# A change to a kernel

A Trainium2 kernel in raw Bass. Each change is traced through the code before it is run; then its result is given, and at the end why.

## The inputs

From the reference program:

~~~python
kernel_name = 'mk_gnn_preln_d2_gnn_r16_a24de4'
~~~

The reference program's inputs, by name, type and shape:

~~~text
x: float32 [6250, 256]
src: int32 [100000]
dst: int32 [100000]
L0_gnn_W0_self: float32 [256, 256]
L0_gnn_W0_neigh: float32 [256, 256]
L0_gnn_b0: float32 [256]
L0_gnn_W1_self: float32 [256, 256]
L0_gnn_W1_neigh: float32 [256, 256]
L0_gnn_b1: float32 [256]
L0_gnn_W2_self: float32 [256, 256]
L0_gnn_W2_neigh: float32 [256, 256]
L0_gnn_b2: float32 [256]
L1_gnn_Wq: float32 [256, 256]
L1_gnn_bq: float32 [256]
L1_gnn_Wk: float32 [256, 256]
L1_gnn_bk: float32 [256]
L1_gnn_Wv: float32 [256, 256]
L1_gnn_bv: float32 [256]
L1_gnn_Wo: float32 [256, 256]
L1_gnn_bo: float32 [256]
L1_gnn_W1: float32 [256, 512]
L1_gnn_b1: float32 [512]
L1_gnn_W2: float32 [512, 256]
L1_gnn_b2: float32 [256]
L1_gnn_bn1_g: float32 [256]
L1_gnn_bn1_b: float32 [256]
L1_gnn_bn2_g: float32 [256]
L1_gnn_bn2_b: float32 [256]
~~~

## The kernel

This version passes the check below. Parts that the changes do not touch are left out, as marked.

~~~python
from contextlib import ExitStack
import concourse.bass as bass
from concourse import mybir
P = 128
ALU = mybir.AluOpType
ACT = mybir.ActivationFunctionType
AX = mybir.AxisListType
F32 = mybir.dt.float32
BF16 = mybir.dt.bfloat16
I32 = mybir.dt.int32
BIG = 1.0e30
EPS = 1e-5
SLOPE = 0.2
HEADS = 8
BJ = 4
BE = P * BJ
SLOTS = 7
AHEAD = 4
CHUNKS = 14
def gnn_kernel(nc, x, src, dst, sage_w, sage_b, Wq, bq, Wk, bk, Wv, bv, Wo, bo, W1, b1, W2, b2,
               bn1_g, bn1_b, bn2_g, bn2_b, out):
    N, D = x.shape
    E = src.shape[0]
    DF = W1.shape[1]
    C = D // HEADS
    KD, KF = D // P, DF // P
    NT = -(-N // P)
    NP = NT * P
    NL = N - (NT - 1) * P
    NB = -(-E // BE)
    EP = NB * BE
    VS = D + HEADS
    AUX = 2 * HEADS + 1
    CB = NB // CHUNKS
    CE = CB * BE
    CP = CHUNKS * HEADS
    COLS = NB * BJ
    BT = 4
    BN = BT * P
    BATCHES = NT // BT
    GO = 7
    ROUNDS = NB // SLOTS
    assert NB % SLOTS == 0 and NB % CHUNKS == 0 and KD == 2 and CP <= P
    assert NT % GO == 0 and BATCHES % 2 == 0 and NT - BATCHES * BT == 1
    def dram(name, shape, dt=F32):
        return nc.dram_tensor(name, shape, dt, kind="Internal").ap()
    tables = [dram(f"h_table{i}", (NP, D)) for i in range(3)]
    x1_dram = dram("x1_dram", (NT, P, D))
    hln_dram = dram("hln_dram", (NT, P, D))
    vs_table = dram("vs_table", (NP, VS))
    v_edges = dram("v_edges", (NB, P, BJ * D))
    dst_ext = dram("dst_ext", (1, EP + 2), I32)
    src_ext = dram("src_ext", (1, EP), I32)
    with ExitStack() as ctx:
        def sb(name, shape, dt=F32):
            return ctx.enter_context(nc.sbuf_tensor(name, shape, dt))
        def ps(name, shape):
            return ctx.enter_context(nc.psum_tensor(name, shape, F32))
        def sem(name):
            return ctx.enter_context(nc.semaphore(name))
        hN_words, ring_words = NT * D, SLOTS * BJ * VS
        T = CE + 2
        arena_words = 4 * T + T // 2 + 2 * COLS * HEADS
        arena = sb("arena", [P, arena_words])
        o_late = 2 * T
        h_nodes = arena[:, 0:hN_words].rearrange("p (t d) -> p t d", d=D)
        o_ring = hN_words
        ring = arena[:, o_ring:o_ring + ring_words].rearrange("p (s w) -> p s w", w=VS)
        o_w = o_ring + ring_words
        w_sage = arena[:, o_w:o_w + 3 * 2 * KD * D].rearrange("p (l k d) -> p l k d", l=3, k=2 * KD)
        o_q = o_w + 3 * 2 * KD * D
        w_qkv = arena[:, o_q:o_q + KD * 3 * D].rearrange("p (k d) -> p k d", k=KD)
        x_rows_o = o_q + KD * 3 * D
        dst_b = arena[:, 0:SLOTS * BE].bitcast(I32).rearrange("p (s e) -> p s e", e=BE)
        alpha_t = arena[0:CP, 0:CE]
        fwd_t = arena[0:CP, T:T + CE]
        bwd_t = arena[0:CP, 2 * T:2 * T + CE]
# ... lines 78 to 84 stand in the diff
        aux_e = arena[:, 0:COLS * AUX].rearrange("p (k a) -> p k a", a=AUX)
        assert COLS * AUX <= 2 * T and x_rows_o + 7 * D <= o_se and ring_words <= 2 * COLS * HEADS
        h_cols = arena[:, o_late:o_late + hN_words].rearrange("p (t f n) -> p t f n", f=KD, n=P)
        v_ring = arena[:, o_se:o_se + SLOTS * BJ * (D + AUX)].rearrange("p (s w) -> p s w", w=D + AUX)
        o_f1 = o_late + hN_words
        f1 = arena[:, o_f1:o_f1 + 2 * KF * BN].rearrange("p (i m n) -> p i m n", i=2, m=KF)
        sums = arena[:, COLS * AUX:COLS * AUX + D + AUX]
        assert o_f1 + 2 * KF * BN <= o_se and COLS * AUX + D + AUX <= o_late
        o_late_w = o_se + SLOTS * BJ * (D + AUX)
        w_o = arena[:, o_late_w:o_late_w + KD * D].rearrange("p (k d) -> p k d", k=KD)
        w_1 = arena[:, o_late_w + KD * D:o_late_w + KD * (D + DF)].rearrange("p (k d) -> p k d", k=KD)
        w_2 = arena[:, o_late_w + KD * (D + DF):o_late_w + KD * (D + DF) + KF * D].rearrange("p (k d) -> p k d", k=KF)
        assert o_late_w + KD * (D + DF) + KF * D <= arena_words
        b_sage = sb("b_sage", [1, 3, D])
        b_qkv = arena[:, x_rows_o:x_rows_o + 3 * D]
        hln = arena[:, x_rows_o + 3 * D:x_rows_o + 4 * D]
        lhs_q = arena[:, x_rows_o + 4 * D:x_rows_o + 5 * D].rearrange("p (k n) -> p k n", n=P)
        cols = sb("cols", [P, 5 * KD + KF + KD])
        ident = sb("ident", [P, P])
        iota_n = sb("iota_n", [P, P])
        part = sb("part", [P, 1])
        tile_base = sb("tile_base", [P, NT])
        node_id = sb("node_id", [P, NT])
        iota_t = sb("iota_t", [P, P])
        zero_l = sb("zero_l", [P, P], BF16)
        zero_r = sb("zero_r", [P, D + AUX], BF16)
        ones_row = sb("ones_row", [1, P])
        src_e = sb("src_e", [P, COLS + SLOTS * BJ], I32)
        dst_i = sb("dst_i", [P, COLS], I32)
        dst_e = sb("dst_e", [P, COLS])
        idx = sb("idx", [P, 2, SLOTS * BJ], I32)
        onehot = sb("onehot", [P, BJ, P])
        s_node = sb("s_node", [P, NT, HEADS])
        tile_block = sb("tile_block", [1, NT + 1], I32)
        need = sb("need", [1, NB + SLOTS], I32)
        NI = NB + SLOTS
        blocks_c = arena[:, o_se:o_se + NI]
        cmp_c = arena[:, o_se + NI:o_se + 2 * NI]
        starts_c, count_c, ones_c = (arena[:, o_se + 2 * NI + i:o_se + 2 * NI + i + 1] for i in range(3))
        need_f = arena[0:1, o_se + 3 * NI:o_se + 4 * NI]
        pads = arena[0:1, o_se + 4 * NI:o_se + 4 * NI + 3 * BE].bitcast(I32).rearrange("a (i e) -> a i e", e=BE)
        tiles3 = sb("tiles3", [P, 3 * D])
        mean, h_self, x_tile = (tiles3[:, i * D:(i + 1) * D] for i in range(3))
        lhs = sb("lhs", [P, 2 * KD, P])
        qk = sb("qk", [P, 2 * D])
        vs_tile = sb("vs_tile", [P, VS])
        small = sb("small", [P, 64])
        bn6 = sb("bn6", [P, KD, NT, 6])
        bn2 = sb("bn2", [P, NT, 2])
        rstd = sb("rstd", [P, NT])
        shift = sb("shift", [P, NT])
        crow = tiles3[0:1, 0:6 * CP].rearrange("a (k q) -> a k q", k=6)
        ccol = sb("ccol", [P, 8])
        banks = ps("banks", [P, 8, 512])
        agg, dense, dense2, aux_ps = (banks[:, i, :] for i in (0, 2, 3, 4))
        tp, tp_q = (banks[:, i, :].rearrange("p (k n) -> p k n", n=P) for i in (1, 5))
        qk_ps = banks[:, 6, :]
        col_of, at = {}, 0
        for name, v, k in (("bo", bo, KD), ("g1", bn1_g, KD), ("b1n", bn1_b, KD), ("g2", bn2_g, KD),
                           ("b2n", bn2_b, KD), ("b2", b2, KD), ("b1", b1, KF)):
            col_of[name] = (at, k, v)
            at += k
        def col(name, k):
            return cols[:, col_of[name][0] + k:col_of[name][0] + k + 1]
        const_in = sem("const_in")
        ext_in = sem("ext_in")
        edges_in = sem("edges_in")
        pads_made = sem("pads_made")
        passed = sem("passed")
        consts_made = sem("consts_made")
        ident_made = sem("ident_made")
        walk_made = sem("walk_made")
        walk_turned = sem("walk_turned")
        block = ctx.enter_context(nc.Block())
        def wait(eng, semaphore, value):
            if not isinstance(value, int) or value > 0:
                eng.wait_ge(semaphore, value)
        def first_and_rest(eng, n, body):
            body(0)
            with eng.Fori(1, n) as t:
                body(t)
        def pipeline(eng, n, depth, step):
            for t in range(depth):
                step(t)
            with eng.Fori(depth, n) as t:
# ... lines 170 to 172 left out
        def there(t):
            return not isinstance(t, int) or 0 <= t < NT
# ... lines 175 to 188 left out
        def setup_sync(sp):
# ... lines 190 to 202 left out
            sp.dma_start(src_e[:, 0:COLS].rearrange("p (b j) -> p b j", j=BJ),
                         src_ext[0:1, :].rearrange("a (b p j) -> (a p) b j", p=P, j=BJ)).then_inc(edges_in, 16)
            for to, of in setup_dmas:
                sp.dma_start(to, of).then_inc(const_in, 16)
        def setup_gpsimd(pool):
# ... lines 208 to 211 left out
            pool.iota(part[:], [[0, 1]], 0, 1, allow_small_or_imprecise_dtypes=True).then_inc(consts_made, 1)
# ... lines 213 to 216 left out
            pool.memset(src_e[:, COLS:], 0).then_inc(consts_made, 1)
# ... lines 218 to 223 left out
        def setup_vector(dve):
            dve.wait_ge(consts_made, NCONST)
            dve.tensor_scalar(ident[:], iota_n[:], part[:, 0:1], None, ALU.is_equal).then_inc(ident_made, 1)
        def walk_tables_vector(dve):
# ... lines 228 to 230 left out
            def link(ins):
                step[0] += 1
                ins.then_inc(walk_made, 1)
                dve.wait_ge(walk_made, step[0])
            link(dve.tensor_copy(dst_e[:], dst_i[:]))
            dve.wait_ge(walk_turned, 1)
            link(dve.tensor_scalar(cmp_c[0:TC, 0:NB], banks[0:TC, 7, 0:NB], starts_c[0:TC], None, ALU.is_lt))
            link(dve.tensor_reduce(count_c[0:TC], cmp_c[0:TC, 0:NB], AX.X, ALU.add))
            link(dve.tensor_scalar(count_c[0:TC], count_c[0:TC], -1.0, 0.0, ALU.add, ALU.max))
            link(dve.tensor_scalar(cmp_c[0:NT], blocks_c[0:NT], count_c[0:NT], None, ALU.is_ge))
            dve.wait_ge(walk_turned, 2)
            link(dve.tensor_copy(tile_block[:], banks[0:1, 6, 0:TC]))
            dve.wait_ge(walk_turned, 3)
            link(dve.tensor_tensor(need_f, banks[0:1, 5, 0:NI], blocks_c[0:1], ALU.add))
            link(dve.tensor_scalar(need_f, need_f, float(BJ), float(BJ), ALU.mult, ALU.add))
# ... lines 246 to 248 left out
        def walk_tables_tensor(pe):
# ... lines 250 to 253 left out
            pe.matmul(banks[0:TC, 7, 0:NB], ones_row[0:1, 0:TC], dst_e[0:1, 0:COLS:BJ], start=True, stop=True).then_inc(walk_turned, 1)
# ... lines 255 to 276 left out
        def norm_x_vector(dve):
            dve.memset(h_nodes[:, NT - 1, :], 0.0).then_inc(pad_zero, 1)
            def fold(g):
# ... lines 280 to 283 left out
                dve.scalar_tensor_tensor(shift[:, t0:t1], bn2[:, t0:t1, 0], -1.0, rstd[:, t0:t1],
                                         ALU.mult, ALU.mult).then_inc(ln_fold, 1)
            for g, (t0, t1) in enumerate(ln_groups):
# ... lines 287 to 293 left out
                dve.tensor_scalar(rstd[:, t0:t1], bn2[:, t0:t1, 1], EPS, None, ALU.add).then_inc(ln_var, 1)
# ... lines 295 to 313 left out
        TOTAL = dict(staged=ROUNDS + 1, slots_free=AHEAD + NB, rows_ready=NB, onehot_used=BJ * PAIRS,
                     onehot_made=BJ * PAIRS, base_moved=NT, agg_done=NT, deg=2 * NT, mean_made=NT, self_made=NT,
                     turned=NT, lhs_made=NT, out_done=NT, h_made=NT, stored=16 * NT, landed=16 * BJ * ROUNDS)
# ... lines 317 to 322 left out
        def gathers(pool, w, table, width, may_fill):
# ... lines 324 to 341 left out
            first_and_rest(pool, ROUNDS // 2, rounds)
        def pairs_of(eng, i):
            return eng.value_load(need[0:1, bass.ds(i, 1)], min_val=0, max_val=BJ * (NB + NT + 1))
        def relay(sp, w):
            sp.sem_inc(W["slots_free"], AHEAD)
            with sp.Fori(0, ROUNDS) as i:
# ... lines 348 to 356 left out
        def base_and_span(dve, w, t):
            b0, b1 = span(dve, t)
            if w > 0 or not isinstance(t, int) or t > 0:
                dve.wait_ge(W["onehot_made"], since("onehot_made", w, (b0 + t) * BJ))
            dve.tensor_scalar(iota_t[:], iota_n[:], tile_base[:, bass.ds(t, 1)], None, ALU.add).then_inc(W["base_moved"], 1)
            return b0, b1
        def onehots(dve, w, t, b0, b1, behind_first=None):
# ... lines 364 to 370 left out
            if behind_first is None:
                with dve.Fori(b0, b1 + 1) as b:
                    of_block(b)
            else:
                of_block(b0)
                behind_first()
                with dve.If(b0 < b1):
                    with dve.Fori(b0 + 1, b1 + 1) as b:
# ... lines 379 to 388 left out
        def sage_tensor(pe, l):
# ... lines 390 to 394 left out
            def sums(t):
# ... lines 396 to 398 left out
                with pe.Fori(b0, b1 + 1) as b:
# ... lines 400 to 436 left out
            if l < 2:
                first_and_rest(pe, NT, step)
            else:
                pipeline(pe, NT, 4, last_layer_step)
        def sage_vector(dve, l):
            def means(t):
# ... lines 443 to 448 left out
                dve.tensor_scalar(mean[:], agg[:, 0:D], small[:, 1:2], None, ALU.mult).then_inc(W["mean_made"], 1)
            def residual(t):
                dve.wait_ge(x_in, 16 * t + 16)
                dve.wait_ge(W["out_done"], since("out_done", l, t + 1))
                dve.tensor_tensor(h_nodes[:, t, :], dense[:, 0:D], x_tile[:], ALU.add).then_inc(W["h_made"], 1)
# ... lines 454 to 460 left out
                dve.tensor_scalar(var_eps, mean_var[:, 1:2], EPS, None, ALU.add).then_inc(Q["var"], 1)
# ... lines 462 to 477 left out
            if l < 2:
                first_and_rest(dve, NT, step)
            else:
                pipeline(dve, NT, 5, last_layer_step)
        def sage_scalar(act, l):
            to = (tables[l + 1].rearrange("(t p) d -> t p d", p=P) if l < 2 else x1_dram)
# ... lines 484 to 490 left out
            def store(t):
                act.wait_ge(W["h_made"], since("h_made", l, t + 1))
                act.dma_start(to[t], h_nodes[:, t, :]).then_inc(W["stored"], 16)
# ... lines 494 to 500 left out
            def x_load(t):
                wait(act, W["h_made"], since("h_made", l, t))
                if isinstance(t, int) and t == NT - 1:
# ... lines 504 to 525 left out
            if l < 2:
                first_and_rest(act, NT, step)
# ... lines 528 to 534 left out
        def norm_fold_vector(dve, t):
# ... lines 536 to 540 left out
            dve.scalar_tensor_tensor(shift1, mean_var[:, 0:1], -1.0, scale1, ALU.mult, ALU.mult).then_inc(Q["fold"], 1)
# ... lines 542 to 574 left out
        def project_vector(dve, t):
            dve.wait_ge(Q["out_done"], t + 1)
            dve.tensor_tensor(qk[:], qk_ps, b_qkv[:, 0:2 * D], ALU.add).then_inc(Q["step"], 1)
            wait(dve, Q["vs_out"], 16 * t)
            dve.tensor_tensor(vs_tile[:, 0:D], dense2[:, 0:D], b_qkv[:, 2 * D:3 * D], ALU.add).then_inc(Q["taken"], 1)
            dve.wait_ge(Q["step"], t * 4 + 1)
            dve.tensor_tensor(qk[:, 0:D], qk[:, 0:D], qk[:, D:2 * D], ALU.mult).then_inc(Q["step"], 1)
            dve.wait_ge(Q["step"], t * 4 + 2)
            dve.tensor_reduce(small[:, 8:8 + HEADS], qk[:, 0:D].rearrange("p (h c) -> p h c", h=HEADS), AX.X,
                              ALU.add).then_inc(Q["step"], 1)
            dve.wait_ge(Q["step"], t * 4 + 3)
            dve.tensor_scalar(s_node[:, t, :], small[:, 8:8 + HEADS], float(C) ** -0.5, None, ALU.mult).then_inc(Q["step"], 1)
# ... lines 587 to 602 left out
        def scan_marks_sync(sp):
# ... lines 604 to 607 left out
            for c in range(CHUNKS):
                sp.dma_start(dst_t[c * HEADS:(c + 1) * HEADS, 0:T],
                             dst_ext[0:1, c * CE:c * CE + T].broadcast_to([HEADS, T])).then_inc(dst_loaded, 16)
            sp.dma_start(dst_i[:].rearrange("p (b j) -> p b j", j=BJ),
                         dst_ext[0:1, 0:EP].rearrange("a (b p j) -> (a p) b j", p=P, j=BJ)).then_inc(dst_loaded, 16)
        def scan_marks_vector(dve):
            def link(step, ins):
                ins.then_inc(scan_step, 1)
                dve.wait_ge(scan_step, step)
            dve.wait_ge(dst_loaded, 16 * (CHUNKS + 1))
            link(1, dve.tensor_tensor(keep_t[:, 0:CE + 1], dst_t[:, 1:T], dst_t[:, 0:T - 1], ALU.is_equal))
            link(2, dve.tensor_scalar(keep_t[:, 0:CE + 1], keep_t[:, 0:CE + 1], -1.0, BIG, ALU.add, ALU.mult))
            link(3, dve.tensor_copy(ends[0], dst_t[:, 1:2]))
            link(4, dve.tensor_copy(ends[1], dst_t[:, CE:CE + 1]))
            link(5, dve.tensor_tensor(same, ends[0], ends[1], ALU.is_equal))
            link(6, dve.tensor_scalar(same, same, -1.0, BIG, ALU.add, ALU.mult))
        def gather_values_sync(sp):
            def one_round(i):
                for s in range(SLOTS):
                    b = i * SLOTS + s
                    sp.wait_ge(W["onehot_used"], since("onehot_used", 3, pairs_of(sp, b)))
                    sp.dma_start(dst_b[:, s, :], dst_ext[0:1, bass.ds(b * BE + 1, BE)].broadcast_to([P, BE])).then_inc(sp_in[s], 16)
                    if s > 0 or not isinstance(i, int):
                        sp.wait_ge(sp_in[s - 1], (i + 1) * 16 if s > 0 else i * 16)
                        sp.sem_inc(A["dst_ready"], 1)
            first_and_rest(sp, ROUNDS, one_round)
            sp.wait_ge(sp_in[SLOTS - 1], ROUNDS * 16)
            sp.sem_inc(A["dst_ready"], 1)
        def gather_values_scalar(act):
            act.sem_inc(A["s_taken"], SLOTS)
            with act.Fori(0, ROUNDS) as i:
                for s in range(SLOTS):
                    act.wait_ge(landed[s], since("landed", 3, (i + 1) * (16 * BJ)))
                    act.activation(s_src[:, bass.ds((i * SLOTS + s) * BJ, BJ), :], ring[:, s * BJ:(s + 1) * BJ, D:VS],
                                   ACT.Copy).then_inc(A["s_taken"], 1)
                    act.dma_start(v_edges[i * SLOTS + s].rearrange("p (j d) -> p j d", d=D),
                                  ring[:, s * BJ:(s + 1) * BJ, 0:D]).then_inc(a_stored[s], 16)
        def gather_values_vector(dve):
            dve.memset(s_dst[:], 0.0).then_inc(A["zeroed"], 1)
            dve.wait_ge(A["zeroed"], 1)
            dve.sem_inc(A["sd_added"], 1)
            with dve.Fori(0, NT) as t:
                b0, b1 = span(dve, t)
                dve.tensor_copy(small[:, 16:17], node_id[:, bass.ds(t, 1)]).then_inc(A["node_made"], 1)
                dve.wait_ge(A["node_made"], t + 1)
                apart(dve)
                def one_hots(b, js):
                    for j in js:
                        dve.wait_ge(W["onehot_used"], since("onehot_used", 3, (b + t) * BJ + j + 1))
                        dve.tensor_scalar(onehot[:, j, :], dst_b[:, b % SLOTS, j:BE:BJ], small[:, 16:17], None,
                                          ALU.is_equal).then_inc(W["onehot_made"], 1)
                def add(b):
                    dve.wait_ge(W["onehot_used"], since("onehot_used", 3, (b + t) * BJ + 2 * BJ))
                    at_b = s_dst[:, bass.ds(b * BJ, BJ), :].rearrange("p k h -> p (k h)")
                    dve.tensor_tensor(at_b, at_b, aux_ps[:, 0:BJ * HEADS], ALU.add).then_inc(A["sd_added"], 1)
                dve.wait_ge(A["dst_ready"], b0 + 1)
                one_hots(b0, range(BJ))
                with dve.If(b0 < b1):
                    with dve.Fori(b0 + 1, b1 + 1) as b:
                        dve.wait_ge(A["dst_ready"], b + 1)
                        one_hots(b, range(BJ // 2))
                        add(b - 1)
                        one_hots(b, range(BJ // 2, BJ))
                add(b1)
        def gather_values_tensor(pe):
            pe.wait_ge(Q["step"], 4 * NT)
            with pe.Fori(0, NT) as t:
                b0, b1 = span(pe, t)
                with pe.Fori(b0, b1 + 1) as b:
                    pe.wait_ge(A["sd_added"], b + t + 1)
                    for j in range(BJ):
                        pe.wait_ge(W["onehot_made"], since("onehot_made", 3, (b + t) * BJ + j + 1))
                        pe.matmul(aux_ps[:, j * HEADS:(j + 1) * HEADS], onehot[:, j, :], s_node[:, t, :],
                                  start=True, stop=True, skip_group_check=True).then_inc(W["onehot_used"], 1)
        B = {n: sem(f"b_{n}") for n in ("step", "turned", "taken", "alpha", "scan", "row", "rowps",
                                        "colps", "max_made", "back", "back_taken", "args", "exps", "aux_made")}
        BG = CB
        def turn_bank(g):
            return banks[:, 5 + g % 2, :].rearrange("p (j n) -> p j n", n=P)
        def softmax_tensor(pe):
            pe.wait_ge(B["alpha"], 1)
            for g in range(BG):
                if g >= 2:
                    pe.wait_ge(B["taken"], g - 1)
                for j in range(BJ):
                    last = pe.transpose(turn_bank(g)[0:CP, j, :], alpha_k[:, g * BJ + j, :], ident[:])
                last.then_inc(B["turned"], 1)
            for d in range(2):
                pe.wait_ge(B["scan"], d + 1)
                for k in range(3):
                    last = pe.transpose(aux_ps[0:1, k * CP:(k + 1) * CP], ccol[0:CP, k:k + 1], ident[0:CP, 0:CP])
# ... lines 699 to 706 stand in the diff
                    last = pe.transpose(turn_bank(g)[:, j, 0:CP], fwd_t[:, g * BE + j:(g + 1) * BE:BJ], ident[0:CP, 0:CP])
                last.then_inc(B["back"], 1)
        def softmax_scalar(act):
            for g in range(BG):
                act.wait_ge(B["turned"], g + 1)
                act.activation(alpha_t[:, g * BE:(g + 1) * BE].rearrange("q (p j) -> q p j", j=BJ),
                               turn_bank(g)[0:CP, :, :].rearrange("q j p -> q p j"), ACT.Copy).then_inc(B["taken"], 1)
            for g in range(BG):
                act.wait_ge(B["back"], g + 1)
                to = max_e.rearrange("p (c k) h -> p k c h", c=CHUNKS)[:, g * BJ:(g + 1) * BJ]
                act.activation(to, turn_bank(g)[:, :, 0:CP].rearrange("p j (c h) -> p j c h", h=HEADS), ACT.Copy).then_inc(B["back_taken"], 1)
            act.wait_ge(B["args"], 1)
            act.activation(aux_e[:, :, HEADS:2 * HEADS], s_dst[:], ACT.Exp).then_inc(B["exps"], 1)
            act.wait_ge(B["args"], 2)
            act.activation(aux_e[:, :, 0:HEADS], s_src[:], ACT.Exp).then_inc(B["exps"], 1)
        def softmax_vector(dve):
            steps = [0]
            def link(ins):
# ... lines 725 to 735 stand in the diff
                dve.wait_ge(a_stored[s], 16 * ROUNDS)
            link(dve.tensor_tensor(s_src[:, late], s_src[:, late], s_dst[:, late], ALU.add))
# ... lines 738 to 745 stand in the diff
                    run, flip = fwd_t, slice(None)
                    keep, out_edge, in_edge = keep_t[:, 0:CE], slice(CE - 1, CE), keep_t[:, 0:1]
                else:
                    run, flip = bwd_t, slice(None, None, -1)
                    keep, out_edge, in_edge = keep_t[:, 1:CE + 1], slice(0, 1), keep_t[:, CE:CE + 1]
                link(dve.tensor_tensor_scan(run[:, flip], keep[:, flip], alpha_t[:, flip], -BIG, ALU.add, ALU.max))
                link(dve.tensor_copy(ccol[0:CP, 0:1], run[:, out_edge]))
                link(dve.tensor_copy(ccol[0:CP, 2:3], in_edge))
                dve.tensor_tensor(ccol[0:CP, 1:2], in_edge, same, ALU.add).then_inc(B["scan"], 1)
                dve.wait_ge(B["rowps"], d + 1)
                link(dve.tensor_copy(crow[0:1, 0:3, :].rearrange("a k (h c) -> a k h c", h=HEADS),
                                     aux_ps[0:1, 0:3 * CP].rearrange("a (k c h) -> a k h c", k=3, h=HEADS)))
                link(dve.tensor_tensor_scan(crow[0:1, 3, flip], crow[0:1, 1, flip], crow[0:1, 0, flip], -BIG, ALU.add, ALU.max))
                link(dve.memset(crow[0:1, 4, :], -BIG))
                to, of = (slice(1, CP), slice(0, CP - 1)) if d == 0 else (slice(0, CP - 1), slice(1, CP))
                link(dve.tensor_tensor(crow[0:1, 4, to], crow[0:1, 3, of], crow[0:1, 2, to], ALU.add))
                dve.tensor_copy(crow[0:1, 5, :].rearrange("a (c h) -> a h c", h=HEADS),
                                crow[0:1, 4, :].rearrange("a (h c) -> a h c", h=HEADS)).then_inc(B["row"], 1)
                dve.wait_ge(B["colps"], d + 1)
                link(dve.tensor_copy(ccol[0:CP, 4:5], dense2[0:CP, 0:1]))
# ... lines 766 to 772 stand in the diff
            dve.tensor_tensor(s_src[:], s_src[:], max_e[:], ALU.subtract).then_inc(B["args"], 1)
            link(dve.tensor_tensor(aux_e[:, :, 2 * HEADS], dst_i[:], dst_e[:], ALU.is_lt))
            dve.wait_ge(B["exps"], 1)
            own = aux_e[:, :, HEADS:2 * HEADS]
            dve.tensor_tensor(own, own, aux_e[:, :, 2 * HEADS:AUX].broadcast_to([P, COLS, HEADS]),
                              ALU.mult).then_inc(B["aux_made"], 1)
        C2 = {n: sem(f"c_{n}") for n in ("aux_there", "rows_ready", "agg_done", "agg_taken", "step", "attn_made", "v_in", "hln_in",
                                         "turned", "lhs_made", "out_done", "h_made", "stats")}
# ... lines 781 to 794 stand in the diff
            with pool.Fori(0, ROUNDS) as i:
                for s in range(SLOTS):
                    pool.wait_ge(sp_in[s], (i + 1) * 16 + 16 * ROUNDS)
                    apart(pool)
                    of_b = bass.ds((i * SLOTS + s) * BJ, BJ)
                    pool.tensor_copy(v_ring[:, s * BJ:(s + 1) * BJ, D:D + AUX], aux_e[:, of_b, :]).then_inc(C2["aux_there"], 1)
                    v = v_ring[:, s * BJ:(s + 1) * BJ, 0:D].rearrange("p j (h c) -> p j h c", h=HEADS)
# ... lines 802 to 808 stand in the diff
                    b0, b1 = span(pe, t)
                    wait(pe, C2["agg_taken"], t)
                    pe.matmul(agg[:, 0:AW], zero_l[:], zero_r[:, 0:AW], start=True, stop=False)
                    with pe.Fori(b0, b1 + 1) as b:
                        pe.wait_ge(C2["aux_there"], b + 1)
                        apart(pe)
                        pe.wait_ge(C2["rows_ready"], b + 1)
                        for j in range(BJ):
                            pe.wait_ge(W["onehot_made"], since("onehot_made", 4, (b + t) * BJ + j + 1))
                            pe.matmul(agg[:, 0:AW], onehot[:, j, :], v_ring[:, (b % SLOTS) * BJ + j, :],
                                      start=False, stop=False).then_inc(W["onehot_used"], 1)
                    pe.matmul(agg[:, 0:AW], zero_l[:], zero_r[:, 0:AW], start=False, stop=True).then_inc(C2["agg_done"], 1)
                if there(t - 1):
                    pe.wait_ge(C2["attn_made"], t)
                    wait(pe, C2["lhs_made"], t - 1)
# ... lines 824 to 829 stand in the diff
                    pe.wait_ge(C2["hln_in"], 16 * (t - 1))
                    for f in range(KD):
                        fs = slice(f * P, (f + 1) * P)
                        for k in range(KD):
                            pe.matmul(dense[:, fs], w_o[:, k, fs], lhs[:, k, :], start=k == 0, stop=False)
                        last = pe.matmul(dense[:, fs], h_self[:, fs], ident[:], start=False, stop=True)
                    last.then_inc(C2["out_done"], 1)
            pipeline(pe, NT, 2, step)
        def weigh_vector(dve):
            own, den = small[:, 8:16], small[:, 16:24]
            step = C2["step"]
            STEPS = 5
            def heads(a):
                return a.rearrange("p (h c) -> p h c", h=HEADS)
            def spread(a):
                return a.rearrange("p (h o) -> p h o", o=1).broadcast_to([P, HEADS, C])
            def attention(t):
                dve.wait_ge(C2["agg_taken"], t + 1)
                dve.tensor_scalar(own, sums[:, D + HEADS:D + 2 * HEADS], sums[:, D + 2 * HEADS:D + AUX], 1.0,
                                  ALU.subtract, ALU.add).then_inc(step, 1)
                dve.wait_ge(step, t * STEPS + 1)
                dve.tensor_tensor(den, sums[:, D:D + HEADS], own, ALU.add).then_inc(step, 1)
                dve.wait_ge(C2["v_in"], 16 * t + 16)
                dve.tensor_tensor(heads(x_tile[:]), heads(x_tile[:]), spread(own), ALU.mult).then_inc(step, 1)
                dve.wait_ge(step, t * STEPS + 2)
                dve.reciprocal(den, den).then_inc(step, 1)
                dve.wait_ge(step, t * STEPS + 4)
                dve.tensor_tensor(x_tile[:], x_tile[:], sums[:, 0:D], ALU.add).then_inc(step, 1)
                dve.wait_ge(step, t * STEPS + 5)
                wait(dve, C2["turned"], t)
                dve.tensor_tensor(heads(mean[:]), heads(x_tile[:]), spread(den), ALU.mult).then_inc(C2["attn_made"], 1)
            def tile_step(t):
                def between():
                    if there(t - 1):
                        attention(t - 1)
                    if there(t - 4):
                        dve.wait_ge(C2["h_made"], KD * (t - 3))
                        apart(dve)
                        tile_stats(dve, t - 4, C2["stats"])
                if there(t):
                    onehots(dve, 4, t, *base_and_span(dve, 4, t), behind_first=between)
                else:
                    between()
            pipeline(dve, NT, 4, tile_step)
        def tile_stats(dve, t, done):
            nodes = NL if isinstance(t, int) and t == NT - 1 else P
            for f in range(KD):
                dve.bn_stats(bn6[:, f, t, :], h_cols[:, t, f, 0:nodes]).then_inc(done, 1)
        def weigh_scalar(act):
            def step(t):
                if there(t):
                    wait(act, C2["attn_made"], t)
                    act.dma_start(x_tile[:], vs_table.rearrange("(t p) d -> t p d", p=P)[t, :, 0:D]).then_inc(C2["v_in"], 16)
                    act.wait_ge(C2["agg_done"], t + 1)
                    act.activation(sums, agg[:, 0:D + AUX], ACT.Copy).then_inc(C2["agg_taken"], 1)
                if there(t - 1):
                    wait(act, C2["out_done"], t - 1)
                    act.dma_start(h_self[:], hln_dram[t - 1]).then_inc(C2["hln_in"], 16)
                    act.wait_ge(C2["turned"], t)
                    act.activation(lhs[:, 0:KD, :], tp[:, 0:KD, :], ACT.Copy).then_inc(C2["lhs_made"], 1)
                if there(t - 2):
                    act.wait_ge(C2["out_done"], t - 1)
                    apart(act)
                    for f in range(KD):
                        act.activation(h_cols[:, t - 2, f, :], dense[:, f * P:(f + 1) * P], ACT.Identity,
                                       bias=col("bo", f)).then_inc(C2["h_made"], 1)
            pipeline(act, NT, 2, step)
        F = {n: sem(f"f_{n}") for n in ("step", "var", "root", "hb_made", "f1_done", "f1_taken", "z_done", "z_made",
                                        "stats2", "x1_in", "zs_made", "turned", "o_made", "o_out")}
        scale, bias, var = (lambda f, i=i: small[:, 32 + 8 * f + i:33 + 8 * f + i] for i in (3, 4, 2))
        FOLD_STEPS = 5 * KD
        def fold_norm(dve, w, gname, bname):
            n = w * FOLD_STEPS
            for f in range(KD):
                mv = small[:, 32 + 8 * f:34 + 8 * f]
                dve.bn_aggr(mv, bn6[:, f, :, :].rearrange("p t s -> p (t s)")).then_inc(F["step"], 1)
                n += 1
                dve.wait_ge(F["step"], n)
                dve.tensor_scalar(var(f), mv[:, 1:2], EPS, None, ALU.add).then_inc(F["var"], 1)
            dve.wait_ge(F["root"], KD * (w + 1))
            for ins in (lambda f: dve.reciprocal(var(f), var(f)),
                        lambda f: dve.tensor_tensor(scale(f), var(f), col(gname, f), ALU.mult),
                        lambda f: dve.tensor_tensor(bias(f), small[:, 32 + 8 * f:33 + 8 * f], scale(f), ALU.mult),
# ... lines 913 to 921 left out
        def batch(i, f):
            if isinstance(i, int) and i == BATCHES:
                return h_cols[:, i * BT:NT, f, :]
            return h_cols[:, bass.ds(i * BT, BT), f, :]
        def nodes_of(i):
            return (NT - BATCHES * BT) * P if isinstance(i, int) and i == BATCHES else BN
        def tiles_of(a, i):
            return a[:, 0:nodes_of(i)].rearrange("p (t n) -> p t n", n=P)
        def feed_forward_vector(dve):
            dve.wait_ge(C2["stats"], KD * NT)
            fold_norm(dve, 0, "g1", "b1n")
            def norm(i):
                for f in range(KD):
                    dve.tensor_scalar(batch(i, f), batch(i, f), scale(f), bias(f), ALU.mult, ALU.add).then_inc(F["hb_made"], 1)
            with dve.Fori(0, BATCHES) as i:
                norm(i)
            norm(BATCHES)
            def residual(i):
                for f in range(KD):
                    dve.wait_ge(F["z_done"], i * KD + f + 1)
                    apart(dve)
                    dve.scalar_tensor_tensor(batch(i, f), tiles_of(banks[:, 4 + f, :], i), col("b2", f), batch(i, f),
                                             ALU.add, ALU.add).then_inc(F["z_made"], 1)
# ... lines 945 to 949 left out
            with dve.Fori(0, BATCHES) as i:
# ... lines 951 to 956 left out
            for g in range(NT // GO):
                dve.wait_ge(F["turned"], g + 1)
                x1_g = h_nodes[:, g * GO:(g + 1) * GO, :].rearrange("p t d -> p (t d)")
                dve.tensor_tensor(x1_g, x1_g, turned_bank(g)[:, 0:GO * D], ALU.add).then_inc(F["o_made"], 1)
        def turned_bank(g):
            return banks[:, g % 2 * 4:g % 2 * 4 + 4, :].rearrange("p k n -> p (k n)")
        def feed_forward_tensor(pe):
            def first(i, half):
                for m in range(KF):
                    wait(pe, F["f1_taken"], KF * (i - 1) + m + 1)
                    for k in range(KD):
                        if m == 0:
                            pe.wait_ge(F["hb_made"], i * KD + k + 1)
                        last = pe.matmul(banks[:, m, 0:nodes_of(i)], w_1[:, k, m * P:(m + 1) * P], batch(i, k),
                                         start=k == 0, stop=k == KD - 1)
                    last.then_inc(F["f1_done"], 1)
            def second(i, half):
                for f in range(KD):
                    wait(pe, F["z_made"], KD * (i - 1) + f + 1)
                    for m in range(KF):
                        if f == 0:
                            pe.wait_ge(F["f1_taken"], i * KF + m + 1)
                        last = pe.matmul(banks[:, 4 + f, 0:nodes_of(i)], w_2[:, m, f * P:(f + 1) * P],
                                         f1[:, half, m, 0:nodes_of(i)], start=m == 0, stop=m == KF - 1)
                    last.then_inc(F["z_done"], 1)
            def two(i2):
                for half in range(2):
                    i = i2 * 2 + half
                    first(i, half)
                    if not (isinstance(i, int) and i == 0):
                        second(i - 1, 1 - half)
            first_and_rest(pe, BATCHES // 2, two)
# ... lines 989 to 1002 left out
        def feed_forward_scalar(act):
# ... lines 1004 to 1014 left out
            first_and_rest(act, BATCHES // 2, two)
# ... lines 1016 to 1018 left out
            for g in range(NT // GO):
                for f in range(KD):
                    of = h_cols[:, g * GO:(g + 1) * GO, f, :]
                    act.activation(of, of, ACT.Identity, bias=bias(f), scale=scale(f)).then_inc(F["zs_made"], 1)
        def feed_forward_sync(sp):
            sp.wait_ge(C2["rows_ready"], NB)
            sp.wait_ge(C2["aux_there"], NB)
            for g in range(NT // GO):
                gs = slice(g * GO, (g + 1) * GO)
# ... lines 1028 to 1081 left out
_INS = ["x", "src", "dst"] + [f"L0_gnn_{n}" for i in range(3) for n in (f"W{i}_self", f"W{i}_neigh", f"b{i}")] + [
    f"L1_gnn_{n}" for n in ("Wq", "bq", "Wk", "bk", "Wv", "bv", "Wo", "bo", "W1", "b1", "W2", "b2",
# ... lines 1084 to 1102 left out
~~~

## The check

Each version is built for the chip and then run in the instruction-level simulator with its race detector on. The run must end, and the outputs must be finite and agree with the reference within bounds. A version can fail by a data race, a semaphore race, a deadlock, NaN or inf, wrong values, a read of memory that it has not written, or a refusal by the build. The simulator fills memory that was never written with NaN and refuses most reads of bytes that still belong to an earlier tile.

## Change 1, to the kernel above

~~~diff
--- before.py
+++ after.py
@@ -78,7 +78,7 @@
         dst_t = arena[0:CP, 3 * T:4 * T].bitcast(I32)
         keep_t = arena[0:CP, 4 * T:4 * T + T // 2].bitcast(BF16)
         alpha_k = arena[:, T:T + COLS * HEADS].rearrange("p (k q) -> p k q", q=CP)
-        max_e = arena[:, 2 * T:2 * T + COLS * HEADS].rearrange("p (k h) -> p k h", h=HEADS)
+        max_e = arena[:, 3 * T:3 * T + COLS * HEADS].rearrange("p (k h) -> p k h", h=HEADS)
         o_se = 4 * T + T // 2
         s_src = arena[:, o_se:o_se + COLS * HEADS].rearrange("p (k h) -> p k h", h=HEADS)
         s_dst = arena[:, o_se + COLS * HEADS:o_se + 2 * COLS * HEADS].rearrange("p (k h) -> p k h", h=HEADS)
@@ -699,8 +699,8 @@
                 last.then_inc(B["rowps"], 1)
                 pe.wait_ge(B["row"], d + 1)
                 pe.matmul(dense2[0:CP, 0:1], crow[0:1, 5, :], ones_row[0:1, 0:1], start=True, stop=True).then_inc(B["colps"], 1)
-            pe.wait_ge(B["max_made"], 1)
             for g in range(BG):
+                pe.wait_ge(B["max_made"], g + 1)
                 if g >= 2:
                     pe.wait_ge(B["back_taken"], g - 1)
                 for j in range(BJ):
@@ -725,11 +725,15 @@
                 steps[0] += 1
                 ins.then_inc(B["step"], 1)
                 dve.wait_ge(B["step"], steps[0])
+            def loops(part):
+                link(dve.tensor_tensor(s_dst[:, part], s_dst[:, part], s_dst[:, part], ALU.add))
+                link(dve.scalar_tensor_tensor(s_dst[:, part], s_dst[:, part], SLOPE, s_dst[:, part], ALU.mult, ALU.max))
             dve.wait_ge(A["sd_added"], NB + NT)
             early = slice(0, (NB - CB) * BJ)
             dve.wait_ge(A["s_taken"], SLOTS + NB - CB)
             link(dve.tensor_tensor(s_src[:, early], s_src[:, early], s_dst[:, early], ALU.add))
             link(dve.scalar_tensor_tensor(s_src[:, early], s_src[:, early], SLOPE, s_src[:, early], ALU.mult, ALU.max))
+            loops(early)
             late = slice((NB - CB) * BJ, COLS)
             dve.wait_ge(A["s_taken"], SLOTS + NB)
             for s in range(SLOTS):
@@ -738,8 +742,7 @@
             link(dve.scalar_tensor_tensor(s_src[:, late], s_src[:, late], SLOPE, s_src[:, late], ALU.mult, ALU.max))
             dve.tensor_copy(alpha_k.rearrange("p k (c h) -> p c k h", c=CHUNKS),
                             s_src.rearrange("p (c k) h -> p c k h", c=CHUNKS)).then_inc(B["alpha"], 1)
-            link(dve.tensor_tensor(s_dst[:], s_dst[:], s_dst[:], ALU.add))
-            link(dve.scalar_tensor_tensor(s_dst[:], s_dst[:], SLOPE, s_dst[:], ALU.mult, ALU.max))
+            loops(late)
             dve.wait_ge(B["taken"], BG)
             for d in range(2):
                 if d == 0:
@@ -766,7 +769,9 @@
                 tmp = bwd_t if d == 0 else alpha_t
                 link(dve.tensor_scalar(tmp, dst_t[:, 1:CE + 1], ends[d], -BIG, ALU.not_equal, ALU.mult))
                 link(dve.scalar_tensor_tensor(run, tmp, ccol[0:CP, 4:5], run, ALU.add, ALU.max))
-            dve.tensor_tensor(fwd_t, fwd_t, bwd_t, ALU.max).then_inc(B["max_made"], 1)
+            for g in range(BG):
+                of = slice(g * BE, (g + 1) * BE)
+                dve.tensor_tensor(fwd_t[:, of], fwd_t[:, of], bwd_t[:, of], ALU.max).then_inc(B["max_made"], 1)
             dve.wait_ge(B["back_taken"], BG)
             link(dve.tensor_tensor(max_e[:], max_e[:], s_dst[:], ALU.max))
             dve.tensor_tensor(s_dst[:], s_dst[:], max_e[:], ALU.subtract).then_inc(B["args"], 1)
@@ -781,14 +786,16 @@
         late_in = sem("late_in")
         def weigh_sync(sp):
             sp.wait_ge(B["exps"], 2)
-            for to, of in ((w_o, Wo), (w_1, W1), (w_2, W2)):
-                sp.dma_start(to, of.rearrange("(k p) n -> p k n", p=P)).then_inc(late_in, 16)
-            with sp.Fori(0, ROUNDS) as i:
+            def one_round(i):
                 for s in range(SLOTS):
                     b = i * SLOTS + s
                     sp.wait_ge(W["onehot_used"], since("onehot_used", 4, pairs_of(sp, b)))
                     sp.dma_start(v_ring[:, s * BJ:(s + 1) * BJ, 0:D],
                                  v_edges[b].rearrange("p (j d) -> p j d", d=D)).then_inc(sp_in[s], 16)
+                if isinstance(i, int):
+                    for to, of in ((w_o, Wo), (w_1, W1), (w_2, W2)):
+                        sp.dma_start(to, of.rearrange("(k p) n -> p k n", p=P)).then_inc(late_in, 16)
+            first_and_rest(sp, ROUNDS, one_round)
         def weigh_gpsimd(pool):
             pool.wait_ge(B["aux_made"], 1)
             pool.wait_ge(B["exps"], 2)
@@ -802,7 +809,6 @@
                     w = aux_e[:, of_b, 0:HEADS].rearrange("p j (h o) -> p j h o", o=1)
                     pool.tensor_tensor(v, v, w.broadcast_to([P, BJ, HEADS, C]), ALU.mult).then_inc(C2["rows_ready"], 1)
         def weigh_tensor(pe):
-            pe.wait_ge(late_in, 48)
             AW = D + AUX
             def step(t):
                 if there(t):
@@ -824,6 +830,8 @@
                     for k in range(KD):
                         last = pe.transpose(tp[:, k, :], mean[:, k * P:(k + 1) * P], ident[:])
                     last.then_inc(C2["turned"], 1)
+                if isinstance(t, int) and t == 1:
+                    pe.wait_ge(late_in, 48)
                 if there(t - 2):
                     pe.wait_ge(C2["lhs_made"], t - 1)
                     wait(pe, C2["h_made"], KD * (t - 2))
~~~

### Trace

1. The hunks, in order.
 - `max_e` moves from `2 * T` to `3 * T` in `arena`.
 - `softmax_tensor`: one wait `max_made >= 1` becomes `max_made >= g + 1` inside the loop.
 - `softmax_vector`: a helper `loops(part)` doubles and leaky-rectifies a part of `s_dst`; it is called on `early`.
 - The two whole-`s_dst` links become `loops(late)`.
 - The single `max` over `fwd_t` becomes `BG` slices of `BE` columns, each incrementing `max_made`.
 - `weigh_sync`: round 0 is peeled, and the three weight DMAs come after its seven `v_ring` loads.
 - `weigh_tensor`: `late_in >= 48` leaves the start and goes into step `t == 1`, before the `t - 2` part.

2. Extent of the new `max_e`. `COLS * HEADS = 14 * CB * 4 * 8 = 448 * CB` words, and `T = 512 * CB + 2`. So 3T + 448·CB is below 4T for any CB. The tensor stays inside the columns of `dst_t`, below `keep_t` at 4T and `s_src` at `o_se`. The total `arena_words` does not change.

3. Does `max_e` destroy `dst_t` while it is still read? The last reads of `dst_t` are `tensor_scalar(tmp, dst_t[:, 1:CE + 1], ends[d], ...)` for d = 0 and 1. Each is wrapped in `link`, so VectorE waits for its completion on `B["step"]`. Only afterwards does VectorE issue the first slice that increments `max_made`. TensorE transposes after `max_made >= 1`, increments `back` on the last transpose, and ScalarE writes `max_e` after `back >= 1`. The chain orders every `dst_t` read before the first `max_e` write. Closed by the `link`.

4. Why move it? With the max split, ScalarE fills group 0 of `max_e` while VectorE may be on slice 2, reading `bwd_t`. At 2T that write would land on `bwd_t`. At 3T it lies past `bwd_t`, which ends at 2T + CE, and past `fwd_t`, which ends at T + CE. The overlap is disjoint in bytes.

5. `max_e` covers 128 partitions, while `dst_t` covers only the first CP = 112. What lived on partitions 112 to 127 of those columns? Depending on sizes, parts of `ring`, `w_sage`, `w_qkv`, `b_qkv`, `hln` and `lhs_q`.
 - The ring's gathered rows are read by ScalarE copies and `v_edges` DMAs; VectorE waits `s_taken >= SLOTS + NB` and `a_stored[s] >= 16 * ROUNDS` for each slot before the scans, so these reads are complete before any `max_made`.
 - The projection weights and `lhs_q` are TensorE operands, and `b_qkv` is read by VectorE. VectorE's bias adds wait `Q["out_done"]` per tile, and these steps precede the softmax chain.
 - `hln` is stored to DRAM by a DMA whose waits are in omitted lines. The same 128-partition tile lies where `dst_t` or `keep_t` may be loaded or made. Its wait cannot be read here. The printed chain is `dst_loaded` to VectorE to `max_made` to ScalarE; a store completed before that load is also before `max_e`.
 No printed line shows a late reader; the omitted store wait is a residual.

6. Readers after `max_e`. VectorE waits `back_taken >= BG`, then reads all of `max_e`; the groups `g * BJ : (g + 1) * BJ` over 14 chunks cover 14 · CB · 4 = COLS columns, so no unwritten word remains. The later `h_cols` from 2T can cover `max_e`. Its ScalarE writes come after ScalarE's own `args >= 2`, incremented by the `s_src - max_e` instruction, the last reader. Closed. `aux_e` spans 952·CB words, below 2T, so it does not touch `max_e`.

7. The sliced max. The last `link` finishes `run` before slice 0. Slices are `g * BE` to `(g + 1) * BE`; CB slices cover CE exactly. Trip g = 0: TensorE waits 1 and reads columns `j : BE : BJ` of slice 0 only. Trip g = 2: waits 3 and `back_taken >= 1`, then reuses bank 5. Last trip: waits CB, and CB increments exist. VectorE is a strict FIFO, and the Trainium skill's ScalarE/VectorE queue statement in the PSUM page supports increments in issue order; each increment is attached to its producing instruction, so it fires on completion. Count g + 1 can therefore be met only by slices 0 to g.

8. PSUM banks 5 and 6. Before the back transposes, VectorE had waited `taken >= BG`, so ScalarE's reads of the forward turns are over before `max_made`. Later reuse has the `back_taken` guard. The split adds no VectorE access to PSUM, so there is no new bank pair.

9. `loops(early)`. Does it change values still needed? The early `s_src` add is linked before `loops(early)` doubles the same `s_dst` columns. The late `s_src` add reads only `s_dst[:, late]`, untouched until `loops(late)`. `early` and `late` partition COLS, so each column is doubled once. `sd_added >= NB + NT` precedes both. In `loops`, the in-place read-after-write is separated by `link`. ScalarE may still be writing late `s_src` columns during `loops(early)`, but those are other bytes. `steps[0]` numbers the two extra links by itself. The operand forms are those of the replaced instructions, on slices.

10. `weigh_sync`, round 0. `i = 0` gives b = 0..6, int indices for `v_edges[b]` and `pairs_of`. Could a wait in this round need TensorE work that now waits on the weights? `gather_values_sync` uses the same `pairs_of(sp, b)` for its first seven buffer fills, and the first two come before any one-hot of that pass can exist, so the first two entries must allow zero pairs. The `need` assembly itself is in omitted lines. Moreover TensorE reaches `late_in` only after the step-0 sums and the tile-1 sums, so a wait on early pairs would not depend on `late_in` unless tiles beyond 1 were needed. The weights then issue before round 1's waits, so they do not depend on slot reuse. `isinstance(i, int)` holds once, giving 3 · 16 = 48.

11. Do the weight DMAs meet live bytes? `o_late_w` starts after `v_ring`, inside or beyond the old `s_src`/`s_dst` words. `exps >= 2` still precedes every DMA here, and both Exp reads are then complete. VectorE's last writes to those words are before `args`. Closed by the retained wait.

12. The removed wait at the start of `weigh_tensor`. It also implied `exps >= 2`. What can TensorE now do early? Its first action zeroes `agg` in bank 0. The softmax uses banks 3, 4, 5 and 6, so bank 0 has no reader there; the last one is `means` in the SAGE pass, whose `mean_made` feeds TensorE's own later work. The first data matmul waits `aux_there`, `rows_ready` and `onehot_made`. GpSimd raises the first two only after `aux_made`, `exps >= 2` and `sp_in`. Step 1's transposes into bank 1 wait `attn_made`.

13. Is `w_o` read before the new wait? `w_o` appears only under `there(t - 2)`. For t = 0 and 1 that is t - 2 < 0, false. The prologue `pipeline(pe, NT, 2, step)` calls t = 0, 1 as ints, so the wait is emitted at t = 1, and the register loop starts at 2. `w_1` and `w_2` are read later on the same engine. Three DMAs share `late_in`, but 48 is the full total, and the Trainium skill's DMA page says only the full count means that all data landed.

14. Weighing. The riskiest access is ScalarE's write of `max_e` over `dst_t`, closed by the linked d = 1 read of `dst_t` before the first `max_made`. The early TensorE start is closed by `aux_there` and `rows_ready`. The residuals are the omitted `hln` store wait and `need` assembly. The forecast is a pass.

Verdict before the run: it passes the check (chance of passing: 88 in 100).

### Result

The version passed the check.

## Why change 1 passed

A near version failed with a data race:

~~~text
RaceCondition: Single-core race (core 0)
WRITE(arena) without proper synchronization with prior op READ(arena) which is DVE instruction #5536, but this WRITE is only synchronized with DVE instructions through #5535.
Prior Instruction I-3824 : DVE TensorTensor out=[dt.float32@arena_set+7682:[[44809, 112], [1, 512]]] in=[dt.float32@arena_set+7682:[[44809, 112], [1, 512]], dt.float32@arena_set+14852:[[44809, 112], [1, 512]]] op=AluOpType.max  update:S[b_max_made]++1
[cut]
~~~

From that version to this one:

~~~diff
--- before.py
+++ after.py
@@ -79,5 +79,5 @@
         keep_t = arena[0:CP, 4 * T:4 * T + T // 2].bitcast(BF16)
         alpha_k = arena[:, T:T + COLS * HEADS].rearrange("p (k q) -> p k q", q=CP)
-        max_e = arena[:, 2 * T:2 * T + COLS * HEADS].rearrange("p (k h) -> p k h", h=HEADS)
+        max_e = arena[:, 3 * T:3 * T + COLS * HEADS].rearrange("p (k h) -> p k h", h=HEADS)
         o_se = 4 * T + T // 2
         s_src = arena[:, o_se:o_se + COLS * HEADS].rearrange("p (k h) -> p k h", h=HEADS)
~~~

The easiest place to break is the split `max`. Group 0 of `max_e` may now be written while VectorE still reads later slices.

The line that keeps it right is `max_e = arena[:, 3 * T:3 * T + COLS * HEADS]`. The near version differs only there, with `2 * T`, the start of `bwd_t`.

Its message fixes the sizes. The row of 44809 words gives `CB` = 14 and T = 7170, so 2T = 14340. The named `max` reads 14852 = 14340 + 512: `bwd_t` slice g = 1. The unnamed writer is synchronized only through #5535, which fits `max_made` at 1, so it is likely ScalarE's group-0 Copy. At 2T that copy's chunk 2 would cover words 896 to 927, inside slice 1 (512 to 1023).

At 3T `max_e` spans 21510 to 27782. That is clear of `fwd_t` and `bwd_t` and inside `dst_t`. The last `dst_t` reads are linked before the first `max_made`, and TensorE's `back` carries that order to ScalarE.

The deciding rule, from the message: a compute instruction's write needs synchronization with every earlier read of its bytes by another engine's compute instruction, and the first `max_made` orders VectorE's work only through slice 0.

On a chip. No chip run of this version is shown, and a pass in the simulator leaves that open.

The trace in hindsight. The forecast was right. Step 4 decided it, naming the `bwd_t` overlap that the near version hit; step 3 closed the new overlap with `dst_t`.

One step is false. Step 5 lists "parts of `ring`" in the columns of `max_e`. With `CB` = 14 the asserts force `NT` = 49 and D = 256, so `ring` ends at 12544 + 7392 = 19936, below 21510. The other buffers it lists do lie there: `w_sage` runs from 19936 to 23008 and `lhs_q` ends at 25824.

Steps 5 and 10 rested on left-out lines, the `hln` store's wait and how `need` is built. The pass settles both for this checker's run.

To carry over. When one wait is split into per-slice waits, check that the buffer the consumer chain writes does not share bytes with slices the producer has still to read; a buffer placed over an input was safe only behind the whole-result wait.
